# Recurrent cell, local-attention transformer layers, gated experts and full attention

A Trainium2 kernel in raw Bass, and a series of changes to it. Each change is traced through the code, then its result is given.

The kernel runs as a sequence of phases, each made of blocks in which the engines execute their own instruction streams, ordered by counting semaphores. `recurrence_phase` walks 1024 time steps in 64 chunks of 16, with the tensor, scalar and vector engines passing each step along and gpsimd adding each finished chunk of `hbuf` to `c.xA` and writing the sum to `c.xB`. `transformer` loops over six layers of windowed attention and a gated feed-forward phase that handles four groups of 512 positions per layer in shared PSUM banks. `experts_phase` and `full_attention_phase` loop over 16 tiles of 128 positions and add their results into `c.X`. Several semaphores are raised once by `start_at_one`, so that waits for a previous turn of a buffer can be met on the first turn.

## The inputs

The reference program's inputs, by name, type and shape:

~~~text
L0_attn_x: float32 [2, 1024, 128]
L0_attn_Wi: float32 [256, 128]
L0_attn_bi: float32 [128]
L0_attn_Wf: float32 [256, 128]
L0_attn_bf: float32 [128]
L0_attn_Wg: float32 [256, 128]
L0_attn_bg: float32 [128]
L0_attn_Wo: float32 [256, 128]
L0_attn_bo: float32 [128]
L0_attn_Weg: float32 [128, 128]
L0_attn_beg: float32 [128]
L0_attn_gamma: float32 [128]
L0_attn_beta: float32 [128]
L0_ffn_Wqkv: float32 [6, 128, 3072]
L0_ffn_q_scale: float32 [6, 64]
L0_ffn_k_scale: float32 [6, 64]
L0_ffn_Wo: float32 [6, 1024, 128]
L0_ffn_ln_g: float32 [6, 128]
L0_ffn_ln_b: float32 [6, 128]
L0_ffn_W1: float32 [6, 128, 682]
L0_ffn_b1: float32 [6, 682]
L0_ffn_W2: float32 [6, 341, 128]
L0_ffn_b2: float32 [6, 128]
L1_attn_weight_qkv: float32 [128, 384]
L1_attn_out_w: float32 [128, 128]
L1_attn_out_b: float32 [128]
L1_ffn_wg1: float32 [128, 32]
L1_ffn_bg1: float32 [32]
L1_ffn_wg2: float32 [32, 40]
L1_ffn_bg2: float32 [40]
L1_ffn_We: float32 [20, 128, 128]
L1_ffn_be: float32 [20, 128]
~~~

## The kernel

This version passes the check below. Parts that the changes do not touch are left out, as marked.

~~~python
from contextlib import ExitStack
from types import SimpleNamespace
import numpy as np
import concourse.bass as bass
from concourse import mybir
F32 = mybir.dt.float32
F16 = mybir.dt.float16
BF16 = mybir.dt.bfloat16
I32 = mybir.dt.int32
ALU = mybir.AluOpType
ACT = mybir.ActivationFunctionType
AX = mybir.AxisListType
P = 128
B, T = 2, 1024
NT = T // P
DEPTH, HEADS, DH, WIN = 6, 16, 64, 32
PAIRS = HEADS // 2
NW = P // WIN
KEYS = 2 * WIN
INNER = HEADS * DH
FF = int(P * 4 * 2 / 3)
FFC = [(0, 128), (128, 128), (256, FF - 256)]
PAD = WIN + 1
GT = 512
NG = T // GT
QK_SCALE = 8.0
RSQRT_SEED = 1597463007.0
NEWTON = 12
NEG = -1e30
LV = 9
CH = 16
EXPERTS, TOPK, GH = 20, 2, 32
def rope_tables():
# ... lines 34 to 45 left out
    four = np.stack([cos * scale * np.float32(QK_SCALE), sin * scale * np.float32(QK_SCALE), cos * inv, sin * inv])
    return np.ascontiguousarray(four.reshape(4, NT, P, DH).transpose(2, 0, 1, 3)).astype(np.float32)
def band_mask():
    i = (np.arange(P) % WIN)[:, None, None]
    j = np.arange(KEYS)[None, None, :]
    seen = np.broadcast_to((j >= i) & (j <= i + WIN), (P, NT, KEYS)).copy()
    seen[:WIN, 0, :WIN] = False
    return np.where(seen, 0.0, NEG).astype(np.float32)
def rsqrt_steps(dve, done, at, v, y, t, least, add):
    k = 0
# ... lines 56 to 68 left out
def is_zero(t):
    return isinstance(t, int) and t == 0
def settle(eng, c):
    eng.sem_inc(c.settled, 1)
def start_at_one(nc, sems):
    with nc.Block() as block:
        @block.sync
        def _(sp):
            for sem in sems:
                sp.sem_inc(sem, 1)
class Chip:
    pass
def scope(nc, ctx):
    def sb(name, shape, dt=F32):
        return ctx.enter_context(nc.sbuf_tensor(name, shape, dt))
    def ps(name, shape, dt=F32):
        return ctx.enter_context(nc.psum_tensor(name, shape, dt))
    held = []
    def sem(name):
        if not held:
            ctx.callback(give_back)
        held.append(nc.alloc_semaphore(name=name))
        return held[-1]
    def give_back():
        nc.clear_and_free_semaphores(held)
        nc.all_engine_barrier()
    return sb, ps, sem
def load_phase(nc, c, d):
    with ExitStack() as ctx:
# ... lines 98 to 110 left out
            def _(pool):
                pool.memset(c.ident[:, :], 0.0).then_inc(ident_done, 1)
                pool.memset(rows[:, :], 0.0).then_inc(cleared, 1)
                pool.wait_ge(ident_done, 1)
                pool.affine_select(out=c.ident[:, :], in_=c.ident[:, :], compare_op=ALU.not_equal, fill=1.0,
                                   base=0, pattern=[[-1, P]], channel_multiplier=1).then_inc(ident_done, 1)
                pool.wait_ge(ident_done, 2)
                settle(pool, c)
                pool.tensor_copy(c.identb[:, :], c.ident[:, :]).then_inc(copied, 1)
                pool.memset(c.xA[:, :, 0:PAD], 0.0).then_inc(cleared, 1)
                pool.memset(c.xB[:, :, 0:PAD], 0.0).then_inc(cleared, 1)
                pool.memset(c.xA[:, :, PAD + T:], 0.0).then_inc(cleared, 1)
                pool.memset(c.ones[:, :], 1.0).then_inc(cleared, 1)
            @block.sync
            def _(sp):
                for b in range(B):
                    sp.dma_start(xt[:, b * NT:(b + 1) * NT, :],
                                 d["L0_attn_x"][b].rearrange("(t p) f -> p t f", p=P)).then_inc(x_in, 16)
                sp.dma_start(maskf[:, :, :], d["mask"]).then_inc(mask_in, 16)
                sp.dma_start(c.rope[:, :, :, :], d["rope"]).then_inc(rest_in, 16)
                sp.dma_start(c.Wqkv[:, :], d["L0_ffn_Wqkv"][0]).then_inc(rest_in, 16)
                sp.dma_start(c.Wo[:, :, :], d["L0_ffn_Wo"][0].rearrange("(j p) n -> p j n", p=P)).then_inc(rest_in, 16)
                sp.wait_ge(rest_in, 16 * 5)
# ... lines 134 to 160 left out
            def _(dve):
                dve.wait_ge(rest_in, 16 * 5)
                for i in range(2):
                    halves = [c.qks[:, j, :].rearrange("p (l a d) -> p l a d", a=2, d=DH // 2) for j in (i, 2 + i)]
                    for a in range(2):
                        dve.tensor_copy(halves[1][:, :, a, :], halves[0][:, :, 1 - a, :]).then_inc(swapped, 1)
            @block.tensor
            def _(pe):
                pe.wait_ge(ident_done, 2)
                pe.wait_ge(x_in, 16 * B)
                for g in range(4):
                    for j in range(4):
                        last = pe.transpose(turned[g][:, j, :], xt[:, g * 4 + j, :], c.ident[:, :])
                    last.then_inc(x_turned, 1)
                pe.wait_ge(rows_in, 16 * (9 + len(single)))
                pe.transpose(turned_rows[:, :], rows[:, :], c.ident[:, :]).then_inc(rows_turned, 1)
def norm_phase(nc, c, name, src, dst, affine=None):
    NGR = B * NG
# ... lines 179 to 193 left out
            def _(pe):
                for g, (b, s) in enumerate(place):
                    for j in range(4):
                        last = pe.transpose(tok[g][:, j, :], src[:, b, s + j * P:s + (j + 1) * P], c.ident[:, :])
                    last.then_inc(tok_ready, 1)
                for g in range(NGR):
                    pe.wait_ge(xn_ready, 4 * (g + 1))
                    for j in range(4):
                        last = pe.transpose(back[g][:, j * P:(j + 1) * P], xn[:, g, j, :], c.ident[:, :])
                    last.then_inc(back_ready, 1)
# ... lines 204 to 222 left out
            def _(act):
                for g, (b, s) in enumerate(place):
                    act.wait_ge(back_ready, g + 1)
                    if affine:
                        gain, offset = (c.cols[:, c.col[x]:c.col[x] + 1] for x in affine)
                        act.activation(dst[:, b, s:s + GT], back[g][:, :], ACT.Identity, bias=offset, scale=gain).then_inc(out_done, 1)
                    else:
                        act.copy(dst[:, b, s:s + GT], back[g][:, :]).then_inc(out_done, 1)
def attention_phase(nc, c, layer, nm):
    s = c.sems[nm]
    base = layer * (B * NT)
    qk, vo, sc = c.qk_ps, c.vo_ps, c.sc_ps
    t1, t2, sq, pr = c.t1, c.t2, c.sq, c.probs
    def slots(emit):
        emit((0, 0), None)
        emit((1, 0), (0, 0))
        def steady(t):
            emit((0, t), (1, t - 1))
            emit((1, t), (0, t))
        return steady, lambda: emit(None, (1, NT - 1))
    def run(eng, stages):
        def emit(one, two):
# ... lines 245 to 250 left out
    def qview(psum):
        return psum.rearrange("p (h d) -> p h d", d=DH)
    def swapped(psum):
        return psum.rearrange("p (h a d) -> p h a d", a=2, d=DH // 2)[:, :, ::-1, :]
    with nc.Block() as block:
        @block.gpsimd
# ... lines 257 to 473 left out
            act.activation(c.scrap[:, :], c.ones[:, 0:1], ACT.Exp).then_inc(s.table_load, 1)
            run(act, stages)
        @block.sync
        def _(sp):
            W1, W2 = c.d["L0_ffn_W1"], c.d["L0_ffn_W2"]
            sp.dma_start(c.W1[:, :], W1[bass.ds(layer, 1)].rearrange("l p n -> p (l n)")).then_inc(s.w_in, 16)
            sp.dma_start(c.W2[:, 0:2, :], W2[bass.ds(layer, 1), 0:256, :].rearrange("l (j p) n -> p (l j) n", p=P)).then_inc(s.w_in, 16)
            w = FFC[2][1]
            sp.dma_start(c.W2[0:w, 2, :], W2[bass.ds(layer, 1), 256:FF, :].rearrange("l p n -> p (l n)")).then_inc(s.w_in, 16)
            sp.wait_ge(s.w_in, 16 * 3 * (layer + 1))
            settle(sp, c)
ATTN_SEMS = ["xs_ready", "qk_done", "sq_done", "ssq_done", "newton", "t_ready", "rot_sum", "rot_ready", "kq_turned",
             "kq_ready", "k_moved", "scored", "max_done", "centred", "exp_done", "rsum_ready", "o_normed", "o_turned", "p_turned",
             "pt_ready", "v_done", "v_ready", "pv_done", "o_ready", "wo_done", "x_done", "table", "table_load", "w_in"]
FFN_SEMS = ["f_xs", "f_tok", "f_stat", "f_aggr", "f_var", "f_newton", "f_xn", "f_turned", "f_xnT", "f_h", "f_gelu",
            "f_prod", "f_out", "f_x", "f_cols", "f_next", "f_load"]
def named_semaphores(sem, nm, names):
    return SimpleNamespace(**{n: sem(f"{nm}_{n}") for n in names})
def ffn_phase(nc, c, layer, nm):
    s = c.sems[nm]
    base = layer * (B * NG)
    tok, back, outp = c.tok_ps, c.back_ps, c.out_ps
    H = c.h_ps
    def groups(eng, body):
        with eng.Fori(0, NG) as g:
            for b in range(B):
                body(b, g, base + 2 * g + b)
    with nc.Block() as block:
        @block.gpsimd
        def _(pool):
            def body(b, g, n):
                pool.wait_ge(s.f_tok, n + 1)
                at = PAD + g * GT
                pool.tensor_copy(c.fxs[0:64, :], c.xB[0:64, b, bass.ds(at, GT)]).then_inc(s.f_xs, 1)
                pool.wait_ge(s.f_xs, 2 * n + 1)
                settle(pool, c)
                pool.tensor_copy(c.fxs[64:P, :], c.xB[64:P, b, bass.ds(at - 1, GT)]).then_inc(s.f_xs, 1)
                pool.wait_ge(s.f_xs, 2 * n + 2)
            groups(pool, body)
        @block.tensor
        def _(pe):
            def body(b, g, n):
                pe.wait_ge(s.f_xs, 2 * n + 2)
                pe.wait_ge(s.f_xn, 4 * n + 1)
                for j in range(4):
                    last = pe.transpose(tok[:, j, :], c.fxs[:, j * P:(j + 1) * P], c.ident[:, :])
                last.then_inc(s.f_tok, 1)
                pe.wait_ge(s.f_xn, 4 * n + 4 + 1)
                pe.wait_ge(s.f_xnT, n + 1)
                for j in range(4):
                    last = pe.transpose(back[:, j * P:(j + 1) * P], c.fxn[:, j, :], c.ident[:, :])
                last.then_inc(s.f_turned, 1)
                pe.wait_ge(s.f_xnT, n + 1 + 1)
                for i, (at, w) in enumerate(FFC):
                    if i < 2:
                        pe.wait_ge(s.f_prod, 3 * n + 1)
                    else:
                        pe.wait_ge(s.f_prod, 3 * n + 1 + 1)
                    gate, lin = H[i % 2]
                    pe.matmul(gate[0:w, :], c.W1[:, FF + at:FF + at + w], c.fxnT[:, :], start=True, stop=True).then_inc(s.f_h, 1)
                    pe.matmul(lin[0:w, :], c.W1[:, at:at + w], c.fxnT[:, :], start=True, stop=True).then_inc(s.f_h, 1)
                pe.wait_ge(s.f_x, n + 1)
                for i, (at, w) in enumerate(FFC):
                    pe.wait_ge(s.f_prod, 3 * n + i + 1 + 1)
                    last = pe.matmul(outp, c.W2[0:w, i, :], c.fh[0:w, i, :], start=(i == 0), stop=(i == 2))
                last.then_inc(s.f_out, 1)
            groups(pe, body)
        @block.vector
        def _(dve):
            dve.tensor_copy(c.lcols[:, :], c.cols[:, bass.ds(layer * LV, LV)]).then_inc(s.f_cols, 1)
            dve.wait_ge(s.f_cols, layer + 1)
            settle(dve, c)
            def body(b, g, n):
                dve.wait_ge(s.f_tok, n + 1 + 1)
                for j in range(4):
                    dve.bn_stats(c.fstat[:, j, :], tok[:, j, :]).then_inc(s.f_stat, 1)
                dve.wait_ge(s.f_stat, 4 * n + 4)
                settle(dve, c)
                for j in range(4):
                    dve.bn_aggr(c.fmv[:, j, :], c.fstat[:, j, :]).then_inc(s.f_aggr, 1)
                dve.wait_ge(s.f_aggr, 4 * n + 4)
                dve.tensor_copy(c.fvar[:, :], c.fmv[:, :, 1]).then_inc(s.f_var, 1)
                dve.wait_ge(s.f_var, n + 1)
                rsqrt_steps(dve, s.f_newton, n * NEWTON, c.fvar[:, :], c.frstd[:, :], c.ftmp[:, :], 0.0, 1e-5)
                dve.wait_ge(s.f_turned, n + 1)
                for j in range(4):
                    dve.tensor_scalar(c.fxn[:, j, :], tok[:, j, :], c.fmv[:, j, 0:1], c.frstd[:, j:j + 1],
                                      ALU.subtract, ALU.mult).then_inc(s.f_xn, 1)
                dve.wait_ge(s.f_out, n + 1)
                for i, (at, w) in enumerate(FFC):
                    dve.wait_ge(s.f_h, 6 * n + 2 * i + 2 + 1)
                    dve.wait_ge(s.f_gelu, 3 * n + i + 1)
                    dve.scalar_tensor_tensor(out=c.fh[0:w, i, :], in0=H[i % 2][1][0:w, :], scalar=c.lcols[0:w, 3 + i:4 + i],
                                             in1=c.fg[0:w, i, :], op0=ALU.add, op1=ALU.mult).then_inc(s.f_prod, 1)
                dve.wait_ge(s.f_out, n + 1 + 1)
                at = PAD + g * GT
                dve.scalar_tensor_tensor(out=c.xA[:, b, bass.ds(at, GT)], in0=outp, scalar=c.lcols[:, 2:3],
                                         in1=c.xB[:, b, bass.ds(at, GT)], op0=ALU.add, op1=ALU.add).then_inc(s.f_x, 1)
            groups(dve, body)
        @block.scalar
        def _(act):
            act.activation(c.scrap[:, :], c.ones[:, 0:1], ACT.Gelu).then_inc(s.f_load, 1)
            act.wait_ge(s.f_cols, layer + 1)
            def body(b, g, n):
                act.wait_ge(s.f_turned, n + 1 + 1)
                act.wait_ge(s.f_h, 6 * n + 1)
                act.activation(c.fxnT[:, :], back, ACT.Identity, bias=c.lcols[:, 1:2], scale=c.lcols[:, 0:1]).then_inc(s.f_xnT, 1)
                act.wait_ge(s.f_prod, 3 * n + 1)
                for i, (at, w) in enumerate(FFC):
                    act.wait_ge(s.f_h, 6 * n + 2 * i + 1 + 1)
                    act.activation(c.fg[0:w, i, :], H[i % 2][0][0:w, :], ACT.Gelu, bias=c.lcols[0:w, 6 + i:7 + i]).then_inc(s.f_gelu, 1)
            groups(act, body)
        @block.sync
        def _(sp):
            nxt = sp.snap((layer + 1) % (DEPTH))
            sp.dma_start(c.Wqkv[:, :], c.d["L0_ffn_Wqkv"][bass.ds(nxt, 1)].rearrange("l p n -> p (l n)")).then_inc(s.f_next, 16)
            sp.dma_start(c.Wo[:, :, :], c.d["L0_ffn_Wo"][bass.ds(nxt, 1)].rearrange("l (j p) n -> p (l j) n", p=P)).then_inc(s.f_next, 16)
            sp.wait_ge(s.f_next, 32 * (layer + 1))
            settle(sp, c)
# ... lines 593 to 598 left out
            def _(dve):
                for b in range(B):
                    dve.scalar_tensor_tensor(out=c.X[:, b, PAD:PAD + T], in0=c.xA[:, b, PAD:PAD + T], scalar=scale, in1=c.X[:, b, PAD:PAD + T],
                                             op0=ALU.mult, op1=ALU.add).then_inc(done, 1)
def transformer(nc, c, nm, dump=None):
    norm_phase(nc, c, nm + "n", c.X, c.xA)
    with ExitStack() as ctx:
        sb, ps, sem = scope(nc, ctx)
        c.rl = sb("rl" + nm, [P, 4, NT * DH])
        with ExitStack() as low:
# ... lines 609 to 616 left out
            c.probs = sb("probs" + nm, [P, HEADS, KEYS])
            c.PT, c.OT = (sb(x + nm, [P, PAIRS * P]) for x in ("PT", "OT"))
            c.fxs, c.fxnT = (sb(x + nm, [P, GT]) for x in ("fxs", "fxnT"))
            c.fxn = sb("fxn" + nm, [P, 4, P])
            c.fg, c.fh = (sb(x + nm, [P, 3, GT]) for x in ("fg", "fh"))
            c.fstat, c.fmv = sb("fstat" + nm, [P, 4, 6]), sb("fmv" + nm, [P, 4, 2])
            c.fvar, c.frstd, c.ftmp = (sb(x + nm, [P, 4]) for x in ("fvar", "frstd", "ftmp"))
            c.lcols = sb("lcols" + nm, [P, LV])
            bank = ps("banks" + nm, [P, 8 * 512])
            c.qk_ps, c.vo_ps, c.sc_ps = bank[:, 0:2048], bank[:, 2048:3072], bank[:, 3072:4096]
            part = lambda i: bank[:, i * 512:(i + 1) * 512]
            c.tok_ps = part(0).rearrange("p (j f) -> p j f", f=P)
            c.back_ps, c.out_ps = part(1), part(2)
            c.h_ps = [(part(3), part(4)), (part(5), part(6))]
            c.sems[nm] = s = named_semaphores(sem, nm, ATTN_SEMS + FFN_SEMS)
            start_at_one(nc, [s.f_tok, s.f_xn, s.f_xnT, s.f_h, s.f_prod, s.f_out, s.f_x, s.f_turned])
            with nc.Fori(0, c.depth) as layer:
                attention_phase(nc, c, layer, nm)
                ffn_phase(nc, c, layer, nm)
    residual_phase(nc, c, nm + "res", 0.5)
GATES = ("i", "f", "o", "g")
def recurrence_phase(nc, c):
    with ExitStack() as ctx:
        sb, ps, sem = scope(nc, ctx)
        Wg = sb("Wgates", [P, 4, 2, P])
        bias = sb("gate_bias", [1, 4, P])
        Weg = sb("Weg", [P, P])
        hbuf = [sb(f"hbuf{i}", [P, B, CH]) for i in range(2)]
        tg, es, sg, ex = sb("tg", [P, B]), sb("es", [P, 3, B]), sb("sg", [P, 3, B]), sb("ex", [P, B])
        cn, fcn = sb("cn", [P, 2, B]), sb("fcn", [P, 2, B])
        ig, oc, rn = sb("ig", [P, B]), sb("oc", [P, B]), sb("rn", [P, B])
        g_bank = [ps(f"g_bank{i}", [P, 512]) for i in range(2)]
        s_bank = [ps(f"s_bank{i}", [P, 512]) for i in range(2)]
        e_bank = ps("e_bank", [P, 512])
        w_in, zeroed = sem("r_w_in"), sem("r_zeroed")
        projected, g_done, s_done, e_done = sem("r_projected"), sem("r_g_done"), sem("r_s_done"), sem("r_e_done")
        tg_ready, es_ready, ex_ready, h_ready = sem("r_tg_ready"), sem("r_es_ready"), sem("r_ex_ready"), sem("r_h_ready")
        sg_done, fcn_done, ig_done, c_done, n_done, oc_done, rn_done, y_done = (
            sem("r_" + x) for x in ("sg_done", "fcn_done", "ig_done", "c_done", "n_done", "oc_done", "rn_done", "y_done"))
        CHUNKS = T // CH
        start_at_one(nc, [h_ready, y_done])
        with nc.Block() as block:
            @block.sync
            def _(sp):
                for i, g in enumerate(GATES):
                    sp.dma_start(Wg[:, i, :, :], c.d[f"L0_attn_W{g}"].rearrange("(a p) n -> p a n", p=P)).then_inc(w_in, 16)
                    sp.dma_start(bias[:, i, :], c.d[f"L0_attn_b{g}"].rearrange("(a n) -> a n", a=1)).then_inc(w_in, 16)
                sp.dma_start(Weg[:, :], c.d["L0_attn_Weg"]).then_inc(w_in, 16)
                sp.wait_ge(w_in, 16 * 9)
            @block.gpsimd
            def _(pool):
                pool.memset(cn[:, :, :], 0.0).then_inc(zeroed, 1)
                pool.memset(hbuf[1][:, :, :], 0.0).then_inc(zeroed, 1)
        with nc.Block() as block:
            @block.tensor
            def _(pe):
                def project(j, at, which):
                    gate, part = which // 2, which % 2
                    if GATES[gate] == "g":
                        out = g_bank[j][:, 0:CH * B].rearrange("p (s b) -> p b s", b=B)
                        first, last = part == 0, False
                    else:
                        out = s_bank[j][:, 0:CH * 3 * B].rearrange("p (s g b) -> p g b s", g=3, b=B)[:, gate]
                        first, last = which == 0, False
                    if part == 0:
                        lhsT, rhs = bias[0:1, gate, :], c.ones[0:1, 0:B * CH].rearrange("p (b s) -> p b s", b=B)
                    else:
                        lhsT, rhs = Wg[:, gate, 0, :], c.xA[:, :, bass.ds(at, CH)]
                    return pe.matmul(out, lhsT, rhs, start=first, stop=last, skip_group_check=True)
                for which in range(8):
                    project(0, PAD, which)
                with pe.Fori(0, CHUNKS // 2) as it:
                    for j in range(2):
                        for s in range(CH):
                            n = it * (2 * CH) + j * CH + s
                            h = hbuf[j][:, :, s - 1] if s else hbuf[1 - j][:, :, CH - 1]
                            pe.wait_ge(h_ready, n + 1)
                            pe.matmul(g_bank[j][:, s * B:(s + 1) * B], Wg[:, 3, 1, :], h, start=False, stop=True,
                                      skip_group_check=True).then_inc(g_done, 1)
                            for gate in range(3):
                                at = (s * 3 + gate) * B
                                last = pe.matmul(s_bank[j][:, at:at + B], Wg[:, gate, 1, :], h, start=False, stop=True,
                                                 skip_group_check=True)
                            last.then_inc(s_done, 1)
                            pe.wait_ge(tg_ready, n + 1)
                            pe.matmul(e_bank[:, 0:B], Weg[:, :], tg[:, :], start=True, stop=True).then_inc(e_done, 1)
                            if s % 2 == 1:
                                project(1 - j, it * (2 * CH) + (PAD + (j + 1) * CH), s // 2)
            @block.scalar
            def _(act):
                act.activation(c.scrap[:, :], c.ones[:, 0:1], ACT.Exp).then_inc(projected, 1)
                with act.Fori(0, CHUNKS // 2) as it:
                    for j in range(2):
                        for s in range(CH):
                            n = it * (2 * CH) + j * CH + s
                            act.wait_ge(g_done, n + 1)
                            act.activation(tg[:, :], g_bank[j][:, s * B:(s + 1) * B], ACT.Tanh).then_inc(tg_ready, 1)
                            act.wait_ge(s_done, n + 1)
                            act.activation(es[:, :, :].rearrange("p g b -> p (g b)"), s_bank[j][:, s * 3 * B:(s + 1) * 3 * B],
                                           ACT.Exp, scale=-1.0).then_inc(es_ready, 1)
                            act.wait_ge(e_done, n + 1)
                            act.activation(ex[:, :], e_bank[:, 0:B], ACT.Exp,
                                           bias=c.cols[:, c.col["L0_attn_beg"]:c.col["L0_attn_beg"] + 1]).then_inc(ex_ready, 1)
            @block.vector
            def _(dve):
                with dve.Fori(0, CHUNKS // 2) as it:
                    for j in range(2):
                        for s in range(CH):
                            n = it * (2 * CH) + j * CH + s
                            if s == CH // 2:
                                dve.wait_ge(y_done, it * 2 + j + 1)
                            dve.wait_ge(es_ready, n + 1)
                            dve.tensor_scalar(sg[:, :, :], es[:, :, :], 1.0, None, ALU.add).then_inc(sg_done, 1)
                            dve.wait_ge(sg_done, 2 * n + 1)
                            dve.reciprocal(sg[:, :, :], sg[:, :, :]).then_inc(sg_done, 1)
                            dve.wait_ge(sg_done, 2 * n + 2)
                            dve.tensor_tensor(fcn[:, :, :], cn[:, :, :], sg[:, 1:2, :].to_broadcast([P, 2, B]), ALU.mult).then_inc(fcn_done, 1)
                            dve.tensor_tensor(ig[:, :], sg[:, 0, :], tg[:, :], ALU.mult).then_inc(ig_done, 1)
                            dve.wait_ge(ig_done, n + 1)
                            dve.tensor_tensor(cn[:, 0, :], ig[:, :], fcn[:, 0, :], ALU.add).then_inc(c_done, 1)
                            dve.wait_ge(ex_ready, n + 1)
                            for b in range(B):
                                dve.scalar_tensor_tensor(out=cn[:, 1, b:b + 1], in0=ex[:, b:b + 1], scalar=sg[:, 0, b:b + 1],
                                                         in1=fcn[:, 1, b:b + 1], op0=ALU.mult, op1=ALU.add).then_inc(n_done, 1)
                            dve.wait_ge(c_done, n + 1)
                            dve.tensor_tensor(oc[:, :], sg[:, 2, :], cn[:, 0, :], ALU.mult).then_inc(oc_done, 1)
                            dve.wait_ge(n_done, 2 * n + 2)
                            dve.reciprocal(rn[:, :], cn[:, 1, :]).then_inc(rn_done, 1)
                            dve.wait_ge(rn_done, n + 1)
                            dve.tensor_tensor(hbuf[j][:, :, s], oc[:, :], rn[:, :], ALU.mult).then_inc(h_ready, 1)
            @block.gpsimd
            def _(pool):
                with pool.Fori(0, CHUNKS // 2) as it:
                    for j in range(2):
                        pool.wait_ge(h_ready, it * (2 * CH) + (j + 1) * CH + 1)
                        at = it * (2 * CH) + (PAD + j * CH)
                        pool.tensor_tensor(c.xB[:, :, bass.ds(at, CH)], hbuf[j][:, :, :], c.xA[:, :, bass.ds(at, CH)],
                                           ALU.add).then_inc(y_done, 1)
def experts_phase(nc, c, nm):
    E, N16 = EXPERTS, B * NT
    EP = E + 8 - TOPK
    with ExitStack() as ctx:
        sb, ps, sem = scope(nc, ctx)
        wg1, wg2, bg1 = sb("wg1" + nm, [P, GH]), sb("wg2" + nm, [GH, 2 * E]), sb("bg1" + nm, [GH, 1])
        bg2, We, be = sb("bg2" + nm, [P, 2 * E]), sb("We" + nm, [P, E, P]), sb("be" + nm, [E, P])
        hT = sb("hT" + nm, [GH, B, T])
        lg, pb, gates = sb("lg" + nm, [P, N16, E]), sb("pb" + nm, [P, N16, EP]), sb("gates" + nm, [P, N16, EP])
        mx, sm = sb("emx" + nm, [P, N16]), sb("esm" + nm, [P, N16])
        top, drop = sb("top" + nm, [P, N16, 8]), sb("drop" + nm, [P, N16, 8])
# ... lines 766 to 768 left out
        with ExitStack() as low:
# ... lines 770 to 775 left out
            with nc.Block() as block:
                @block.sync
                def _(sp):
                    with nc.allow_non_contiguous_dma(reason="a short vector to a column"):
                        sp.dma_start(bg1[:, :], c.d["L1_ffn_bg1"].rearrange("(p a) -> p a", a=1)).then_inc(small_in, 16)
                    sp.dma_start(wg1[:, :], c.d["L1_ffn_wg1"]).then_inc(small_in, 16)
                    sp.dma_start(wg2[:, :], c.d["L1_ffn_wg2"]).then_inc(small_in, 16)
                    sp.dma_start(bg2[:, :], c.d["L1_ffn_bg2"].partition_broadcast(P)).then_inc(small_in, 16)
                    sp.dma_start(be[:, :], c.d["L1_ffn_be"]).then_inc(small_in, 16)
                    sp.dma_start(We[:, :, :], c.d["L1_ffn_We"].rearrange("e p n -> p e n")).then_inc(w_in, 16)
                    sp.wait_ge(w_in, 16)
                    sp.wait_ge(small_in, 16 * 5)
                @block.gpsimd
                def _(pool):
                    pool.memset(pb[:, :, E:EP], -1.0).then_inc(filled, 1)
                    pool.memset(drop[:, :, TOPK:8], -1.0).then_inc(filled, 1)
# ... lines 792 to 809 left out
                def _(act):
                    for g in range(4):
                        act.wait_ge(h_done, g + 1)
                        act.activation(hT[:, g // 2, (g % 2) * GT:(g % 2 + 1) * GT], h_ps[g][0:GH, :], ACT.Gelu, bias=bg1[:, :]).then_inc(gelu, 1)
                    act.wait_ge(soft, 3)
                    act.activation(pb[:, :, 0:E], lg[:, :, :], ACT.Exp).then_inc(exped, 1)
                    for g in range(4):
                        act.wait_ge(gt_turned, g + 1)
                        act.copy(gT[:, g // 2, (g % 2) * GT:(g % 2 + 1) * GT], h_ps[g][0:E, :]).then_inc(gt_ready, 1)
                @block.vector
                def _(dve):
# ... lines 821 to 826 left out
                    def wide(a, w=E):
                        return a.unsqueeze(2).to_broadcast([P, N16, w])
                    dve.wait_ge(logits, 1)
                    dve.wait_ge(filled, 2)
# ... lines 831 to 837 left out
                    step(dve.tensor_tensor(pb[:, :, 0:E], pb[:, :, 0:E], wide(sm[:, :]), ALU.mult))
                    for n in range(N16):
                        last = dve.max(top[:, n, :], pb[:, n, 0:E])
                    step(last)
                    step(dve.tensor_copy(drop[:, :, 0:TOPK], top[:, :, 0:TOPK]))
                    for n in range(N16):
                        dve.match_replace(out=gates[:, n, :], in_to_replace=drop[:, n, :], in_values=pb[:, n, :],
                                          imm_value=0.0).then_inc(topped, 1)
                    dve.wait_ge(topped, N16)
                    dve.tensor_tensor(gates[:, :, 0:E], pb[:, :, 0:E], gates[:, :, 0:E], ALU.subtract).then_inc(topped, 1)
        with ExitStack() as low:
            _, ps, sem = scope(nc, low)
            z_ps, o_ps = ps("ez" + nm, [P, E * P]), ps("eo" + nm, [P, 512])
            x_taken, z_done, y_done, turned, added = (sem(nm + x) for x in ("x_taken", "z_done", "y_done", "turned", "added"))
            start_at_one(nc, [added, y_done])
            with nc.Block() as block:
                def tiles(eng, body):
                    with eng.Fori(0, NT) as t:
                        for b in range(B):
                            body(b, t, t * B + b)
                @block.gpsimd
                def _(pool):
                    def body(b, t, n):
                        pool.wait_ge(added, n + 1)
                        settle(pool, c)
                        pool.tensor_copy(xt[b][:, :], c.xA[:, b, bass.ds(PAD + t * P, P)]).then_inc(x_taken, 1)
                    tiles(pool, body)
                @block.tensor
                def _(pe):
                    def body(b, t, n):
                        pe.wait_ge(x_taken, n + 1)
                        for i in range(5):
                            pe.wait_ge(y_done, n * E + 0 + 1)
                            pe.matmul(z_ps[:, i * 512:(i + 1) * 512], xt[b][:, :],
                                      We[:, 4 * i:4 * i + 4, :].rearrange("p e n -> p (e n)"), start=True, stop=True).then_inc(z_done, 1)
                        pe.wait_ge(y_done, (n + 1) * E + 1)
                        for i in range(2):
                            pe.matmul(o_ps[:, 0:P], y[b][i][:, :], c.ident[:, :], start=(i == 0), stop=False)
                        pe.matmul(o_ps[:, 0:P], be[:, :], gT[:, b, bass.ds(t * P, P)], start=False, stop=True).then_inc(turned, 1)
                    tiles(pe, body)
                @block.vector
                def _(dve):
                    def body(b, t, n):
                        for e in range(E):
                            if e % 4 == 0:
                                dve.wait_ge(z_done, 5 * n + e // 4 + 1)
                            gate = c.gates_now[:, e:e + 1]
                            z = z_ps[:, e * P:(e + 1) * P]
                            acc = y[b][e % 2][:, :]
                            if e == 0:
                                dve.tensor_copy(c.gates_now[:, :], gates[:, bass.ds(b * NT + t, 1), 0:E].rearrange("p n e -> p (n e)")).then_inc(c.gates_sem, 1)
                                dve.wait_ge(c.gates_sem, n + 1)
                            if e < 2:
                                dve.tensor_scalar(acc, z, gate, None, ALU.mult).then_inc(y_done, 1)
                            else:
                                dve.wait_ge(y_done, n * E + e - 1 + 1)
                                dve.scalar_tensor_tensor(out=acc, in0=z, scalar=gate, in1=acc, op0=ALU.mult, op1=ALU.add).then_inc(y_done, 1)
                        dve.wait_ge(turned, n + 1)
                        at = PAD + t * P
                        dve.scalar_tensor_tensor(out=c.X[:, b, bass.ds(at, P)], in0=o_ps[:, 0:P], scalar=0.5,
                                                 in1=c.X[:, b, bass.ds(at, P)], op0=ALU.mult, op1=ALU.add).then_inc(added, 1)
                    c.gates_now = ctx.enter_context(nc.sbuf_tensor("gates_now" + nm, [P, E], F32))
                    c.gates_sem = sem(nm + "gates_taken")
                    tiles(dve, body)
def full_attention_phase(nc, c):
    BAND = P // 4
    with ExitStack() as ctx:
        sb, ps, sem = scope(nc, ctx)
        w, ow, owT = sb("w_qkv", [P, 3 * P]), sb("ow", [P, P]), sb("owT", [P, P])
        xh, wh = sb("xh", [P, B, T], F16), sb("wh", [P, 3 * P], F16)
        qT, kT = sb("qT", [P, B, T]), sb("kT", [P, B, T])
        V = sb("V", [P, B * NT, P])
# ... lines 910 to 919 left out
            def _(sp):
                sp.dma_start(w[:, :], c.d["L1_attn_weight_qkv"]).then_inc(w_in, 16)
                sp.dma_start(ow[:, :], c.d["L1_attn_out_w"]).then_inc(w_in, 16)
            @block.vector
            def _(dve):
                xa = c.xA[:, :, PAD:PAD + T]
                dve.tensor_copy(xh[:, :, :], xa).then_inc(rounded, 1)
                dve.wait_ge(w_in, 32)
                dve.tensor_copy(wh[:, :], w[:, :]).then_inc(rounded, 1)
                dve.wait_ge(rounded, 2)
                for lo in (0, P - BAND):
                    rows = slice(lo, lo + BAND)
                    dve.tensor_copy(c.xA[rows, :, PAD:PAD + T], xh[rows, :, :]).then_inc(rounded, 1)
                    dve.tensor_copy(w[rows, :], wh[rows, :]).then_inc(rounded, 1)
# ... lines 934 to 951 left out
            def _(act):
                for what in range(2):
                    for g in range(4):
                        act.wait_ge(made, 4 * what + g + 1)
                        act.activation((qT, kT)[what][:, g // 2, (g % 2) * GT:(g % 2 + 1) * GT], part(4 * what + g), ACT.Copy,
                                       scale=(float(P) ** -0.5, 1.0)[what]).then_inc(evacuated, 1)
                for g in range(4):
                    act.wait_ge(made, 8 + g + 1)
                    act.copy(V[:, 4 * g:4 * g + 4, :].rearrange("p n d -> p (n d)"), part(g)).then_inc(evacuated, 1)
                act.wait_ge(turned_w, 1)
                act.copy(owT[:, :], part(4)[:, 0:P]).then_inc(evacuated, 1)
        q_taken, scored, maxed, negated, exped = sem("fa_q_taken"), sem("fa_scored"), sem("fa_maxed"), sem("fa_negated"), sem("fa_exped")
        inverted, normed, p_turned, pt_ready = sem("fa_inverted"), sem("fa_normed"), sem("fa_p_turned"), sem("fa_pt_ready")
        y_done, y_ready, o_done, added = sem("fa_y_done"), sem("fa_y_ready"), sem("fa_o_done"), sem("fa_added")
        start_at_one(nc, [scored, exped, pt_ready, y_ready, added, p_turned, y_done])
        s_ps, t_ps, y_ps, o_ps = [part(0, 2), part(2, 2)], part(4, 2), part(6), part(7)
        with nc.Block() as block:
            def tiles(eng, body):
                with eng.Fori(0, NT) as t:
                    for b in range(B):
                        body(b, t, t * B + b)
            @block.gpsimd
            def _(pool):
                with pool.Fori(0, NT) as t:
                    for b in range(B):
                        n = t * B + b
                        pool.wait_ge(scored, t * B + 1)
                        settle(pool, c)
                        pool.tensor_copy(qs[b][:, :], qT[:, b, bass.ds(t * P, P)]).then_inc(q_taken, 1)
            @block.tensor
            def _(pe):
# ... lines 983 to 989 left out
                def rest(b, t, n):
# ... lines 991 to 997 left out
                    for k in range(NT):
                        last = pe.matmul(y_ps[:, 0:P], V[:, b * NT + k, :], pT[b][:, k * P:(k + 1) * P], start=(k == 0), stop=(k == NT - 1))
                    last.then_inc(y_done, 1)
                    pe.wait_ge(y_ready, n + 1 + 1)
                    pe.wait_ge(added, n + 1)
                    pe.matmul(o_ps[:, 0:P], owT[:, :], yT[b][:, :], start=True, stop=True).then_inc(o_done, 1)
                with pe.Fori(0, NT) as t:
# ... lines 1005 to 1009 left out
            def _(dve):
                with dve.Fori(0, NT) as t:
# ... lines 1012 to 1023 left out
                    for b in range(B):
# ... lines 1025 to 1028 left out
                        dve.scalar_tensor_tensor(out=c.X[:, b, bass.ds(at, P)], in0=o_ps[:, 0:P], scalar=bias,
                                                 in1=c.X[:, b, bass.ds(at, P)], op0=ALU.add, op1=ALU.add).then_inc(added, 1)
            @block.scalar
            def _(act):
                act.activation(c.scrap[:, :], c.ones[:, 0:1], ACT.Exp).then_inc(turned_w, 1)
                with act.Fori(0, NT) as t:
                    for b in range(B):
                        n = t * B + b
                        act.wait_ge(negated, n + 1)
                        act.wait_ge(p_turned, t * B + 1)
                        act.activation(pr[b][:, :], s_ps[b], ACT.Exp, bias=mx[b][:, 0:1], accum_out=sm[b][:, 0:1]).then_inc(exped, 1)
                    for b in range(B):
                        n = t * B + b
                        act.wait_ge(p_turned, n + 1 + 1)
                        act.wait_ge(y_done, t * B + 1)
                        act.copy(pT[b][:, :], t_ps).then_inc(pt_ready, 1)
                        act.wait_ge(y_done, n + 1 + 1)
                        act.copy(yT[b][:, :], y_ps[:, 0:P]).then_inc(y_ready, 1)
def output_phase(nc, c, src, out):
# ... lines 1048 to 1054 left out
            def _(pe):
                for g in range(4):
                    for j in range(4):
                        b, t = g // 2, (g % 2) * 4 + j
                        last = pe.transpose(turned[g][:, j, :], src[:, b, PAD + t * P:PAD + (t + 1) * P], c.ident[:, :])
                    last.then_inc(o_turned, 1)
            @block.vector
            def _(dve):
                for g in range(4):
                    dve.wait_ge(o_turned, g + 1)
                    dve.tensor_copy(ot[:, 4 * g:4 * g + 4, :], turned[g][:, :, :]).then_inc(o_copied, 1)
            @block.sync
            def _(sp):
                for g in range(4):
                    b, t = g // 2, (g % 2) * 4
                    sp.wait_ge(o_copied, g + 1)
                    sp.dma_start(out[b, t * P:(t + 4) * P, :].rearrange("(t p) f -> p t f", p=P),
                                 ot[:, 4 * g:4 * g + 4, :]).then_inc(stored, 16)
                sp.wait_ge(stored, 16 * 4)
def program(nc, names, *aps):
    d = dict(zip(names, aps))
    out = aps[-1]
    with ExitStack() as ctx:
        sb, ps, sem = scope(nc, ctx)
        c = Chip()
        c.d, c.sems = d, {}
        c.settled = sem("settled")
        stage = 5
        c.depth = DEPTH
        c.X, c.xA, c.xB = (sb(x, [P, B, PAD + T + CH]) for x in ("X", "xA", "xB"))
        c.ident, c.identb = sb("ident", [P, P]), sb("identb", [P, P], BF16)
        c.ones, c.scrap = sb("ones", [P, P]), sb("scrap", [P, 1])
# ... lines 1087 to 1114 left out
_INS = ['L0_attn_x', 'L0_attn_Wi', 'L0_attn_bi', 'L0_attn_Wf', 'L0_attn_bf', 'L0_attn_Wg', 'L0_attn_bg', 'L0_attn_Wo',
# ... lines 1116 to 1119 left out
def kernel(**inputs):
    import concourse.bacc as _bacc
    from concourse.bass_utils import run_bass_kernel_spmd as _run
    nc = _bacc.Bacc("TRN2", target_bir_lowering=False, num_devices=1)
    arrays = {name: np.ascontiguousarray(inputs[name]) for name in _INS}
    arrays["rope"] = rope_tables()
    arrays["mask"] = band_mask()
    args = [nc.dram_tensor(f"in_{k}", a.shape, mybir.dt.from_np(a.dtype), kind="ExternalInput").ap() for k, a in arrays.items()]
    args.append(nc.dram_tensor("out", (B, T, P), F32, kind="ExternalOutput").ap())
    program(nc, list(arrays), *args)
    r = _run(nc, [{f"in_{k}": a for k, a in arrays.items()}], core_ids=[0])
    return r.results[0]["out"]
~~~

## The check

Each version is built for the chip and then run in the instruction-level simulator with its race detector on. The run must end, and the outputs must be finite and agree with the reference within bounds. A version can fail by a data race (a PSUM bank conflict among them), a semaphore race, a deadlock, NaN or inf, wrong values, a read of memory that it has not written, or a refusal by the build. The simulator fills memory that was never written with NaN and refuses most reads of bytes that still belong to an earlier tile.

## Change 1, to the kernel above

This one passes the check and is taken as given; some later changes start from it.

~~~diff
--- before.py
+++ after.py
@@ -1,5 +1,4 @@
 from contextlib import ExitStack
-from types import SimpleNamespace
 import numpy as np
 import concourse.bass as bass
 from concourse import mybir
@@ -485,10 +484,12 @@
 ATTN_SEMS = ["xs_ready", "qk_done", "sq_done", "ssq_done", "newton", "t_ready", "rot_sum", "rot_ready", "kq_turned",
              "kq_ready", "k_moved", "scored", "max_done", "centred", "exp_done", "rsum_ready", "o_normed", "o_turned", "p_turned",
              "pt_ready", "v_done", "v_ready", "pv_done", "o_ready", "wo_done", "x_done", "table", "table_load", "w_in"]
-FFN_SEMS = ["f_xs", "f_tok", "f_stat", "f_aggr", "f_var", "f_newton", "f_xn", "f_turned", "f_xnT", "f_h", "f_gelu",
+FFN_SEMS = ["f_xs", "f_tok", "f_stat", "f_aggr", "f_var", "f_newton", "f_xn", "f_back", "f_xnT", "f_h", "f_gelu",
             "f_prod", "f_out", "f_x", "f_cols", "f_next", "f_load"]
-def named_semaphores(sem, nm, names):
-    return SimpleNamespace(**{n: sem(f"{nm}_{n}") for n in names})
+class Sems:
+    def __init__(self, sem, nm, names):
+        for n in names:
+            self.__dict__[n] = sem(f"{nm}_{n}")
 def ffn_phase(nc, c, layer, nm):
     s = c.sems[nm]
     base = layer * (B * NG)
@@ -522,7 +523,7 @@
                 pe.wait_ge(s.f_xnT, n + 1)
                 for j in range(4):
                     last = pe.transpose(back[:, j * P:(j + 1) * P], c.fxn[:, j, :], c.ident[:, :])
-                last.then_inc(s.f_turned, 1)
+                last.then_inc(s.f_back, 1)
                 pe.wait_ge(s.f_xnT, n + 1 + 1)
                 for i, (at, w) in enumerate(FFC):
                     if i < 2:
@@ -555,7 +556,7 @@
                 dve.tensor_copy(c.fvar[:, :], c.fmv[:, :, 1]).then_inc(s.f_var, 1)
                 dve.wait_ge(s.f_var, n + 1)
                 rsqrt_steps(dve, s.f_newton, n * NEWTON, c.fvar[:, :], c.frstd[:, :], c.ftmp[:, :], 0.0, 1e-5)
-                dve.wait_ge(s.f_turned, n + 1)
+                dve.wait_ge(s.f_back, n + 1)
                 for j in range(4):
                     dve.tensor_scalar(c.fxn[:, j, :], tok[:, j, :], c.fmv[:, j, 0:1], c.frstd[:, j:j + 1],
                                       ALU.subtract, ALU.mult).then_inc(s.f_xn, 1)
@@ -575,7 +576,7 @@
             act.activation(c.scrap[:, :], c.ones[:, 0:1], ACT.Gelu).then_inc(s.f_load, 1)
             act.wait_ge(s.f_cols, layer + 1)
             def body(b, g, n):
-                act.wait_ge(s.f_turned, n + 1 + 1)
+                act.wait_ge(s.f_back, n + 1 + 1)
                 act.wait_ge(s.f_h, 6 * n + 1)
                 act.activation(c.fxnT[:, :], back, ACT.Identity, bias=c.lcols[:, 1:2], scale=c.lcols[:, 0:1]).then_inc(s.f_xnT, 1)
                 act.wait_ge(s.f_prod, 3 * n + 1)
@@ -628,8 +629,8 @@
             c.tok_ps = part(0).rearrange("p (j f) -> p j f", f=P)
             c.back_ps, c.out_ps = part(1), part(2)
             c.h_ps = [(part(3), part(4)), (part(5), part(6))]
-            c.sems[nm] = s = named_semaphores(sem, nm, ATTN_SEMS + FFN_SEMS)
-            start_at_one(nc, [s.f_tok, s.f_xn, s.f_xnT, s.f_h, s.f_prod, s.f_out, s.f_x, s.f_turned])
+            c.sems[nm] = Sems(sem, nm, ATTN_SEMS + FFN_SEMS)
+            start_at_one(nc, [c.sems[nm].__dict__[x] for x in ("f_tok", "f_xn", "f_xnT", "f_h", "f_prod", "f_out", "f_x", "f_back")])
             with nc.Fori(0, c.depth) as layer:
                 attention_phase(nc, c, layer, nm)
                 ffn_phase(nc, c, layer, nm)
~~~

## Change 2, on top of change 1

~~~diff
--- before.py
+++ after.py
@@ -545,7 +545,7 @@
             dve.wait_ge(s.f_cols, layer + 1)
             settle(dve, c)
             def body(b, g, n):
-                dve.wait_ge(s.f_tok, n + 1 + 1)
+                dve.wait_ge(s.f_tok, n + 1)
                 for j in range(4):
                     dve.bn_stats(c.fstat[:, j, :], tok[:, j, :]).then_inc(s.f_stat, 1)
                 dve.wait_ge(s.f_stat, 4 * n + 4)
@@ -556,17 +556,17 @@
                 dve.tensor_copy(c.fvar[:, :], c.fmv[:, :, 1]).then_inc(s.f_var, 1)
                 dve.wait_ge(s.f_var, n + 1)
                 rsqrt_steps(dve, s.f_newton, n * NEWTON, c.fvar[:, :], c.frstd[:, :], c.ftmp[:, :], 0.0, 1e-5)
-                dve.wait_ge(s.f_back, n + 1)
+                dve.wait_ge(s.f_back, n)
                 for j in range(4):
                     dve.tensor_scalar(c.fxn[:, j, :], tok[:, j, :], c.fmv[:, j, 0:1], c.frstd[:, j:j + 1],
                                       ALU.subtract, ALU.mult).then_inc(s.f_xn, 1)
-                dve.wait_ge(s.f_out, n + 1)
+                dve.wait_ge(s.f_out, n)
                 for i, (at, w) in enumerate(FFC):
-                    dve.wait_ge(s.f_h, 6 * n + 2 * i + 2 + 1)
+                    dve.wait_ge(s.f_h, 6 * n + 2 * i + 2)
                     dve.wait_ge(s.f_gelu, 3 * n + i + 1)
                     dve.scalar_tensor_tensor(out=c.fh[0:w, i, :], in0=H[i % 2][1][0:w, :], scalar=c.lcols[0:w, 3 + i:4 + i],
                                              in1=c.fg[0:w, i, :], op0=ALU.add, op1=ALU.mult).then_inc(s.f_prod, 1)
-                dve.wait_ge(s.f_out, n + 1 + 1)
+                dve.wait_ge(s.f_out, n + 1)
                 at = PAD + g * GT
                 dve.scalar_tensor_tensor(out=c.xA[:, b, bass.ds(at, GT)], in0=outp, scalar=c.lcols[:, 2:3],
                                          in1=c.xB[:, b, bass.ds(at, GT)], op0=ALU.add, op1=ALU.add).then_inc(s.f_x, 1)
~~~

The change lowers by one the vector engine's waits on `f_tok`, `f_back`, `f_out` and `f_h` in `ffn_phase`, leaving the `start_at_one` call and the other engines as they are. Two things are to be checked: whether the `f_tok` wait holds `bn_stats` until group `n`'s transposes into `tok` finish, and whether the last `f_out` wait holds the read of `outp` until group `n`'s matmuls finish.

`start_at_one` puts `f_tok` at 1, and the tensor engine adds one after each group's four transposes into `tok`, so group n's transposes bring it to n + 2. The vector engine asks for n + 1. In layer 0, group 0, the initial 1 meets `dve.wait_ge(s.f_tok, n + 1)`. The transposes wait for `f_xs` at 2, from two gpsimd copies, and for `f_xn` at 1, its initial value. Nothing therefore orders the four `dve.bn_stats` against those transposes in either direction.

`tok` is `part(0)`: one bank, all 128 partitions. The Trainium skill's PSUM page says that two engines on one bank and quadrant at the same time collide and that the hardware does not arbitrate. The statistics can also be taken from the bank's earlier contents.

`f_out` also starts at 1, group n's matmuls bring it to n + 2, and the last wait asks for n + 1, so `outp` can be read before them. The `f_h` waits fall one short likewise; the `f_back` wait does too, though the vector engine's `f_gelu` waits in group n - 1 still cover it. All three stand behind `bn_stats` in the body, so the race on `tok` is met first.

Verdict: it fails with a data race.

Result: the version failed with a data race.

~~~text
PsumBankConflict: PSUM bank conflict (core 0): PE WRITE(banksa) and the earlier DVE READ(banksa) both use PSUM bank 0, partitions 0-31, and nothing orders them: the earlier instruction is DVE instruction #458 and engine PE is only synchronized with DVE instructions through #453. Two engines may not access one 2048-byte PSUM bank within the same 32-partition quadrant at the same time, reads included and whether or not their bytes overlap (here partitions 0-127 on DVE and 0-127 on PE): the bank is one single-ported RAM per partition and the hardware does not arbitrate. On trn2 the NEFF runs to completion and NRT reports TRAINIUM_NC_ERROR_TYPE_PSUM_COLLISION (NRT_EXEC_COMPLETED_WITH_ERR, code 1004), a colliding read can return corrupted data and a colliding Activation or DVE write is mostly dropped; measured for every pairing of a PE write, an Activation read or write and a DVE read or write in one block, clean across quadrants and across banks. Order the two with a semaphore wait, or put them on different banks. (neuron-cc's scheduler fences such pairs, in a pass concourse does not run; Tile serializes the accesses to each PSUM bank.)
[cut]
~~~

## Change 3, on top of change 1

~~~diff
--- before.py
+++ after.py
@@ -850,7 +850,6 @@
             _, ps, sem = scope(nc, low)
             z_ps, o_ps = ps("ez" + nm, [P, E * P]), ps("eo" + nm, [P, 512])
             x_taken, z_done, y_done, turned, added = (sem(nm + x) for x in ("x_taken", "z_done", "y_done", "turned", "added"))
-            start_at_one(nc, [added, y_done])
             with nc.Block() as block:
                 def tiles(eng, body):
                     with eng.Fori(0, NT) as t:
@@ -859,7 +858,7 @@
                 @block.gpsimd
                 def _(pool):
                     def body(b, t, n):
-                        pool.wait_ge(added, n + 1)
+                        pool.wait_ge(added, n)
                         settle(pool, c)
                         pool.tensor_copy(xt[b][:, :], c.xA[:, b, bass.ds(PAD + t * P, P)]).then_inc(x_taken, 1)
                     tiles(pool, body)
@@ -868,10 +867,10 @@
                     def body(b, t, n):
                         pe.wait_ge(x_taken, n + 1)
                         for i in range(5):
-                            pe.wait_ge(y_done, n * E + 0 + 1)
+                            pe.wait_ge(y_done, n * E + 0)
                             pe.matmul(z_ps[:, i * 512:(i + 1) * 512], xt[b][:, :],
                                       We[:, 4 * i:4 * i + 4, :].rearrange("p e n -> p (e n)"), start=True, stop=True).then_inc(z_done, 1)
-                        pe.wait_ge(y_done, (n + 1) * E + 1)
+                        pe.wait_ge(y_done, (n + 1) * E)
                         for i in range(2):
                             pe.matmul(o_ps[:, 0:P], y[b][i][:, :], c.ident[:, :], start=(i == 0), stop=False)
                         pe.matmul(o_ps[:, 0:P], be[:, :], gT[:, b, bass.ds(t * P, P)], start=False, stop=True).then_inc(turned, 1)
@@ -891,7 +890,7 @@
                             if e < 2:
                                 dve.tensor_scalar(acc, z, gate, None, ALU.mult).then_inc(y_done, 1)
                             else:
-                                dve.wait_ge(y_done, n * E + e - 1 + 1)
+                                dve.wait_ge(y_done, n * E + e - 1)
                                 dve.scalar_tensor_tensor(out=acc, in0=z, scalar=gate, in1=acc, op0=ALU.mult, op1=ALU.add).then_inc(y_done, 1)
                         dve.wait_ge(turned, n + 1)
                         at = PAD + t * P
~~~

The change removes the initial increment of `added` and `y_done` in `experts_phase` and lowers by one the waits on them in the gpsimd, tensor and vector bodies. Two things are to be checked: whether the vector wait at `n * E + e - 1` covers the earlier write of the `acc` it reads, and whether the tensor waits on `y_done` still protect `z_ps` and `y[b]` across tiles.

Each of a tile's 20 experts attaches one `y_done` increment to its vector instruction, so from 0 expert e of tile n brings the count to n·E + e + 1. The `acc` that expert e reads, `y[b][e % 2][:, :]`, was last written by expert e - 2, whose increment is number n·E + e - 1, exactly the threshold. Only expert e - 1 can still be outstanding, and it uses the other accumulator. The PSUM page of the Trainium skill gives VectorE a strict FIFO queue, so expert e - 1 does not supply that count in place of e - 2.

Before refilling `z_ps` the tensor engine waits for `n * E + 0`, all 20n reads of earlier tiles; at n = 0 there are none. Before reading `y[b]` it waits for `(n + 1) * E`, the last write of tile n. The vector engine leaves the tile behind `dve.wait_ge(turned, n + 1)`, raised by the last matmul, so those reads precede any rewrite. Gpsimd's `added` wait of n covers the n earlier tiles' closing instructions, which read `o_ps`.

Verdict: it passes the check.

Result: the version passed the check.

## Change 4, to the kernel above

~~~diff
--- before.py
+++ after.py
@@ -849,7 +849,6 @@
             _, ps, sem = scope(nc, low)
             z_ps, o_ps = ps("ez" + nm, [P, E * P]), ps("eo" + nm, [P, 512])
             x_taken, z_done, y_done, turned, added = (sem(nm + x) for x in ("x_taken", "z_done", "y_done", "turned", "added"))
-            start_at_one(nc, [added, y_done])
             with nc.Block() as block:
                 def tiles(eng, body):
                     with eng.Fori(0, NT) as t:
@@ -858,7 +857,7 @@
                 @block.gpsimd
                 def _(pool):
                     def body(b, t, n):
-                        pool.wait_ge(added, n + 1)
+                        pool.wait_ge(added, n)
                         settle(pool, c)
                         pool.tensor_copy(xt[b][:, :], c.xA[:, b, bass.ds(PAD + t * P, P)]).then_inc(x_taken, 1)
                     tiles(pool, body)
@@ -867,10 +866,10 @@
                     def body(b, t, n):
                         pe.wait_ge(x_taken, n + 1)
                         for i in range(5):
-                            pe.wait_ge(y_done, n * E + 0 + 1)
+                            pe.wait_ge(y_done, n * E + 0)
                             pe.matmul(z_ps[:, i * 512:(i + 1) * 512], xt[b][:, :],
                                       We[:, 4 * i:4 * i + 4, :].rearrange("p e n -> p (e n)"), start=True, stop=True).then_inc(z_done, 1)
-                        pe.wait_ge(y_done, (n + 1) * E + 1)
+                        pe.wait_ge(y_done, (n + 1) * E)
                         for i in range(2):
                             pe.matmul(o_ps[:, 0:P], y[b][i][:, :], c.ident[:, :], start=(i == 0), stop=False)
                         pe.matmul(o_ps[:, 0:P], be[:, :], gT[:, b, bass.ds(t * P, P)], start=False, stop=True).then_inc(turned, 1)
~~~

The change removes the initial increment of `added` and `y_done` in `experts_phase` and lowers by one the gpsimd and tensor waits on them, leaving the vector wait at `n * E + e - 1 + 1` as printed. Two things are to be checked: whether increments issued before that vector wait can reach its threshold, and whether the tensor waits on `y_done` still protect `z_ps` and `y[b]` across tiles.

`y_done` is raised only by the vector engine, once for each of a tile's 20 experts. Ahead of expert e's wait in tile n stand 20n increments from earlier tiles and e from experts 0 to e - 1. The threshold `n * E + e - 1 + 1` is n·E + e, the same number, so it asks for every earlier expert and none that follows. At n = 0, e = 2 it asks for 2 and two have been issued. Expert e - 1 needs its `z_done` count and, from expert 2 on, its own `y_done` wait, which is met in the same way, and the five z matmuls of the tile wait for `x_taken` and for `n * E + 0`, so no circle closes. The write of `acc` by expert e - 2 is among those covered.

At `n * E + 0` the tensor engine has all 20n reads of `z_ps` from earlier tiles behind it, and at n = 0 there are none. At `(n + 1) * E` both accumulators of tile n are final. The vector wait on `turned`, raised by the tile's last matmul, then holds the vector engine in the tile until `y[b]` has been read. Gpsimd's `added` wait of n covers the n earlier tiles' closing instructions, which read `o_ps`, and the tensor engine follows it through `x_taken`.

Verdict: it passes the check.

Result: the version passed the check.
